# A change to a kernel

A Trainium2 kernel in raw Bass. Each change is traced through the code before it is run; then its result is given, and at the end why.

## The inputs

The reference program's inputs, by name, type and shape:

~~~text
x: float32 [4, 256, 256]
fside_BxSxS_0: float32 [4, 256, 256]
cond_512: float32 [4, 64]
L0_cond_w: float32 [256]
L0_cond_u: float32 [256]
L0_attn_W: float32 [256, 256]
L0_attn_g1: float32 [16]
L0_attn_g2: float32 [16]
L0_attn_g3: float32 [16]
L0_cond2_w: float32 [256]
L0_cond2_u: float32 [256]
L0_ffn_weight: bfloat16 [256, 256]
L0_ffn_bias: bfloat16 [256]
L1_cond_w: float32 [256]
L1_cond_u: float32 [256]
L1_attn_w_q: float32 [256, 256]
L1_attn_w_k: float32 [256, 256]
L1_attn_w_v: float32 [256, 256]
L1_attn_w_o: float32 [256, 256]
L1_cond2_w: float32 [256]
L1_cond2_u: float32 [256]
L1_ffn_w1: float32 [1024, 256]
L1_ffn_w2: float32 [256, 1024]
~~~

## The kernel

This version passes the check below. Parts that the changes do not touch are left out, as marked.

~~~python
from contextlib import ExitStack
import numpy as np
import concourse.bass as bass
from concourse import mybir
ALU = mybir.AluOpType
ACT = mybir.ActivationFunctionType
AX = mybir.AxisListType.X
F32 = mybir.dt.float32
BF16 = mybir.dt.bfloat16
F16 = mybir.dt.float16
UP = 1024.0
FP8 = mybir.dt.float8e4
P = 128
B, T, C = 4, 256, 256
HALF = C // P
TT = T // P
SEG = HALF * T
N = B * SEG
H, D = 16, 16
SLOT = 32
CH = 4
PAIRS = H // 2
LAYERS = 4
HID = 4 * C
EXP30 = float(np.exp(np.float32(30.0)))
ROUND = 12582912.0
EPS_RMS = float(np.finfo(np.float32).eps)
EPS_Q8 = 1e-6
EPS_BIT = 1e-5
BLOCKED = -1e30
QSCALE = float(D) ** -0.5
LOADS = ["ld_k0", "ld_k1", "ld_k2", "ld_k3", "ld_x0", "ld_x1", "ld_x2", "ld_x3", "ld_vec", "ld_cond",
         "ld_ident", "ld_gains", "ld_gcol", "ld_attn0", "ld_ffn0", "ld_attn1", "ld_rope", "ld_w1", "ld_w2"]
STEPS = [
# ... lines 35 to 39 left out
    "gains_done", "ln_bias","qk0_done", "e0_done", "sums_done", "pv0_done", "y0_done", "ytr0_done", "yT0_done",
    "out0_done", "vcols_done", "rows0_done", "turned0_done",
    "amax_done", "w8max_done", "w8bc_done", "w8_done", "xmax_done", "xbc_done", "xq8_done", "ffn0_done", "y8_done",
    "qkproj_done", "vproj_done", "v_ones", "rope_done", "qkp_done", "v1_done", "qtr_done", "qTb_done", "ktr_done",
# ... lines 44 to 49 left out
def build(nc, xT_d, kT_d, vec_d, cond_d, gains_d, gcol_d, attn0_d, ffn0_d, bias0_d, attn1_d, w1_d, w2_d,
          ident_d, rope_d, out_d):
    ctx = ExitStack()
    with ctx:
        def sb(name, shape, dt=F32):
            return ctx.enter_context(nc.sbuf_tensor(name, shape, dt))
        S = {n: ctx.enter_context(nc.semaphore(n)) for n in LOADS + STEPS}
# ... lines 57 to 62 left out
        G = [sb(f"G{l}", [P, N]) for l in range(LAYERS)]
        EU = [sb(f"EU{i}", [P, N]) for i in range(2)]
        DT = [sb(f"DT{i}", [P, N + 8]) for i in range(2)]
        RING = 2
# ... lines 67 to 94 left out
        w8q = sb("w8q", [P, HALF, C], FP8)
        bias8 = sb("bias8", [P, HALF], BF16)
        rope = sb("rope", [P, TT, 2, D])
        kp = sb("kp", [P, 2, 2 * TT * H, SLOT])
        TP = [sb(f"TP{i}", [P, CH, T]) for i in range(4)]
        E = sb("E", [P, 4, 2, 2 * T])
        vt = sb("vt", [P, 3, TT * H, 2 * D])
        rsum = sb("rsum", [P, 2, 4, TT])
        rrec = sb("rrec", [P, 4, 4, TT])
        ytmp = sb("ytmp", [P, TT, 4, D])
        yc = sb("yc", [P, 2, T])
        ytok = sb("ytok", [P, TT, C])
        yT = sb("yT", [P, HALF, T])
        sq = kp[:, 0, TT * H:TT * H + TT * H // 2, :].rearrange("p a b -> p (a b)")
        ss = sb("ss", [P, TT * H])
        rs = sb("rs", [P, TT * H])
        pm = cond[:, 2, 0:B]
        sc8 = cond[:, 2, 8:16]
        wsc = cond[:, 2, 16:24]
        fs = cond[:, 0:2, :].rearrange("p n (a b c) -> p (n a) b c", a=2, b=16)
        def f16(i, half):
            return TP[i][:].rearrange("p c t -> p (c t)").bitcast(F16)[:, half * CH * T:(half + 1) * CH * T] \
                .rearrange("p (c t) -> p c t", c=CH)
        khl, khigh = [f16(i, 0) for i in range(2)], [f16(i, 1) for i in range(2)]
        qhigh, qlow = [f16(2 + i, 0) for i in range(2)], [f16(2 + i, 1) for i in range(2)]
        qT1 = [TP[3], DT[0][:, 0:CH * T].rearrange("p (c t) -> p c t", c=CH)]
        kT1 = [TP[0], TP[1], TP[2]]
        bfv = DT[1][:, 0:2 * CH * T].bitcast(BF16).rearrange("p (n c t) -> p n c t", n=4, c=CH)
        qTb = [bfv[:, 0], bfv[:, 1]]
        kTb = [bfv[:, 2], bfv[:, 3]]
        rot1 = [nf[:, i, :].rearrange("p (h d) -> p h d", d=D) for i in range(2)]
        rot2 = [nb[:, i, :].rearrange("p (h d) -> p h d", d=D) for i in range(2)]
        w1a = G[0][:, :].rearrange("p (h n c) -> p h n c", h=HALF, n=4)
        otile = G[1][:, 0:2 * C].rearrange("p (i c) -> p i c", i=2)
        xq8 = nf[:, 0, :].bitcast(FP8)
        y8 = mv[:, :, :].rearrange("p r c -> p (r c)").bitcast(BF16).rearrange("p (b c) -> p b c", b=B)
        w1f = ek[:, :]
        w2f = ekv[:, :]
        w1q = vf[:, 0:N // 2].bitcast(BF16)
        w2q = vf[:, N // 2:N].bitcast(BF16)
        x3tok = [G[2][:, i * SEG:(i + 1) * SEG].rearrange("p (u c) -> p u c", u=TT) for i in range(B)]
        xrnd = [df[:, i, :].rearrange("p (u c) -> p u c", u=TT) for i in range(2)]
        xqb = [mv[:, i, 0:SEG // 2].bitcast(BF16).rearrange("p (u c) -> p u c", u=TT) for i in range(2)]
        xqT = [db[:, i // 2, (i % 2) * SEG // 2:(i % 2 + 1) * SEG // 2].bitcast(BF16)
               .rearrange("p (u k t) -> p u k t", u=TT, k=HALF) for i in range(B)]
        hrelu = [EU[0][:, i * HID:(i + 1) * HID] for i in range(2)]
        hsq = [EU[1][:, i * HID:(i + 1) * HID] for i in range(2)]
        hqb = [kT[:, i * HID // 2:(i + 1) * HID // 2].bitcast(BF16) for i in range(2)]
        hqT = [kT[:, HID + i * HID // 2:HID + (i + 1) * HID // 2].bitcast(BF16) for i in range(2)]
        PS = ctx.enter_context(nc.psum_tensor("PS", [P, 4, 512], F32))
        PM = ctx.enter_context(nc.psum_tensor("PM", [P, 2, 512], F32))
        PO = ctx.enter_context(nc.psum_tensor("PO", [P, 2, 512], F32))
        def seg(b, lo=0, n=SEG):
            return slice(b * SEG + lo, b * SEG + lo + n)
        def halves(tile):
            return tile[:, 0:N].rearrange("p (b h t) -> p b h t", b=B, h=HALF)
        def wkv_at(n):
            return n // B, n % B, n % RING
        def wkv_slot(p):
            return {0: 0, 3: 1, 6: 2}.get(p % PAIRS, -1)
        def wkv_step(p):
            return B + 3 * (p // PAIRS) + wkv_slot(p)
        def vt_col(buf, row):
            return vt[:, buf, row, :]
        def head_rows(c, g):
            return 4 * c + g
        SLOTS0 = B * PAIRS + 8
        TILES = B * TT
        FFN1_SLOT = [B * PAIRS + 2 + t + (6 if t >= TILES - TT else 0) for t in range(TILES)]
        SLOTS1 = range(-2 * PAIRS, FFN1_SLOT[-1] + 7)
        LEAD = 10
        def max_bank(n):
            return 2 if n >= LEAD or n % 2 == 0 else 0
        def ffn1_tiles(p, lag):
            return [t for t in range(TILES) if FFN1_SLOT[t] + lag == p]
        block = ctx.enter_context(nc.Block())
        @block.sync
        def _(sp):
            for b in range(B):
                sp.dma_start(kT[:, seg(b)], kT_d[:, seg(b)]).then_inc(S[f"ld_k{b}"], 16)
                if b == 0:
                    sp.dma_start(cond[:], cond_d.partition_broadcast(P)).then_inc(S["ld_cond"], 16)
                    sp.dma_start(vec[:], vec_d).then_inc(S["ld_vec"], 16)
            for b in range(B):
                sp.dma_start(xT[:, seg(b)], xT_d[:, seg(b)]).then_inc(S[f"ld_x{b}"], 16)
            sp.dma_start(w0[:], attn0_d).then_inc(S["ld_attn0"], 16)
            sp.dma_start(ident[:], ident_d).then_inc(S["ld_ident"], 16)
            sp.dma_start(gains[:], gains_d.partition_broadcast(P)).then_inc(S["ld_gains"], 16)
            sp.dma_start(gcol[:], gcol_d).then_inc(S["ld_gcol"], 16)
            sp.dma_start(w8[:], ffn0_d).then_inc(S["ld_ffn0"], 16)
            sp.dma_start(bias8[:], bias0_d).then_inc(S["ld_ffn0"], 16)
            sp.dma_start(rope[:], rope_d).then_inc(S["ld_rope"], 16)
            sp.wait_ge(S["a_done"], B)
            sp.dma_start(w1a, attn1_d).then_inc(S["ld_attn1"], 16)
            sp.wait_ge(S["scan_done"], 4 * LAYERS * B)
            sp.wait_ge(S["m_done"], LAYERS * B)
            sp.dma_start(w1f, w1_d).then_inc(S["ld_w1"], 16)
            sp.dma_start(w2f, w2_d).then_inc(S["ld_w2"], 16)
            for t in range(B * TT):
                sp.wait_ge(S["res_done"], t + 1)
                sp.dma_start(out_d[t * P:(t + 1) * P, :], otile[:, t % 2, :]).then_inc(S[f"stored{t % 2}"], 16)
            for i in range(2):
                sp.wait_ge(S[f"stored{i}"], 16 * B * TT // 2)
        @block.gpsimd
        def _(pool):
            count = [0]
            def link(ins):
                count[0] += 1
                ins.then_inc(S["pool_chain"], 1)
                pool.wait_ge(S["pool_chain"], count[0])
            def decay_zero(l):
                pool.wait_ge(S["decay_wide"], l + 1)
                nc.gpsimd.memset(DT[l % 2][:, 0:N + 1:T], 0.0).then_inc(S["decay_tile"], 1)
            def wkv(n):
                l, b, r = wkv_at(n)
                m = EU[l % 2][:, seg(b)]
                pool.wait_ge(S["m_done"], n + 1)
                if n >= RING:
                    pool.wait_ge(S["gate_ready"], n + 1 - RING)
                if n < B:
                    nc.gpsimd.tensor_tensor(mv[:, r], m, vf[:, seg(b)], ALU.mult).then_inc(S["mv_done"], 1)
                else:
                    link(nc.gpsimd.tensor_tensor(mv[:, r], m, vf[:, seg(b)], ALU.mult))
                pool.wait_ge(S["scan_done"], 4 * (n + 1))
                link(nc.gpsimd.tensor_tensor(df[:, r], df[:, r], db[:, r], ALU.add))
                nc.gpsimd.tensor_tensor(df[:, r], df[:, r], m, ALU.add).then_inc(S["den_ready"], 1)
                if n >= B:
                    link(nc.gpsimd.tensor_tensor(nf[:, r], nf[:, r], nb[:, r], ALU.add))
                    nc.gpsimd.tensor_tensor(nf[:, r], nf[:, r], mv[:, r], ALU.add).then_inc(S["num_ready"], 1)
            def v_rows(b):
                pool.wait_ge(S["k0_done"], b + 1)
                if b >= 2:
                    pool.wait_ge(S["pv0_done"], CH * (b - 1))
                nc.gpsimd.tensor_tensor(vt[:, b % 2, :, 0:D], kp[:, b % 2, 0:TT * H, 0:D],
                                        gains[:, 2, None, :].broadcast_to([P, TT * H, D]),
                                        ALU.mult).then_inc(S["v0_done"], 1)
# ... lines 231 to 241 left out
            nc.gpsimd.memset(kp[:, 0], 0.0).then_inc(S["pads_set"], 1)
            wkv(0)
            wkv(1)
            decay_zero(1)
            wkv(2)
            nc.gpsimd.memset(kp[:, 1], 0.0).then_inc(S["pads_set"], 1)
            pool.wait_ge(S["gains_done"], 1)
            v_rows(0)
            wkv(3)
            decay_zero(2)
            nc.gpsimd.memset(ones[:], 1.0).then_inc(S["pads_set"], 1)
            for p in range(B * PAIRS):
                if wkv_slot(p) >= 0:
                    wkv(wkv_step(p))
                if p == 12:
                    decay_zero(3)
# ... lines 258 to 290 left out
        def _(act):
            nc.scalar.preload_act_table_set("exp_and_others")
            def tanh(s, b):
                if s == 0:
                    act.wait_ge(S[f"ld_x{b}"], 16)
                else:
                    act.wait_ge(S["x_done"], B * (s - 1) + b + 1)
                if s == 1:
                    act.wait_ge(S["proj0_done"], b + 1)
                if s == 2:
                    act.wait_ge(S["xq8_done"], b + 1)
                if s == 3:
                    act.wait_ge(S["vproj_done"], b + 1)
                nc.scalar.activation(sg[:, seg(b)], xT[:, seg(b)], ACT.Tanh, scale=0.5).then_inc(S["tanh_done"], 1)
            def eu(l):
                if l >= 2:
                    act.wait_ge(S["den_ready"], B * (l - 1))
                for h in range(HALF):
                    nc.scalar.activation(halves(EU[l % 2])[:, :, h, :], halves(kT)[:, :, h, :], ACT.Exp,
                                         bias=vec[:, 1, l, h:h + 1]).then_inc(S["eu_done"], 1)
            def wkv(n):
                l, b, r = wkv_at(n)
                act.wait_ge(S["den_ready"], n + 1)
                nc.scalar.activation(df[:, r], df[:, r], ACT.Ln, bias=lnmin[:]).then_inc(S["ln_done"], 1)
                act.wait_ge(S["ln_done"], n + 1)
                nc.scalar.activation(df[:, r], df[:, r], ACT.Exp, scale=-1.0).then_inc(S["rec_done"], 1)
            def decay_wide(l):
                act.wait_ge(S["decay_ready"], 1 + LAYERS)
                if l >= 2:
                    act.wait_ge(S["scan_done"], 4 * B * (l - 1))
                nc.scalar.activation(DT[l % 2][:, 0:N].rearrange("p (s t) -> p s t", t=T),
                                     dec[:, l].rearrange("p b h -> p (b h)")[:, :, None]
                                     .broadcast_to([P, B * HALF, T]), ACT.Copy).then_inc(S["decay_wide"], 1)
            for b in range(B):
                act.wait_ge(S[f"ld_k{b}"], 16)
                nc.scalar.activation(ek[:, seg(b)], kT[:, seg(b)], ACT.Exp).then_inc(S["ek_raw"], 1)
                if b == 0:
                    act.wait_ge(S["ld_vec"], 16)
                    nc.scalar.activation(ew[:], vec[:, 0], ACT.Exp).then_inc(S["decay_exp"], 1)
                    act.wait_ge(S["decay_exp"], 1)
                    nc.scalar.activation(dw[:], ew[:], ACT.Exp, scale=-1.0).then_inc(S["decay_exp"], 1)
                    act.wait_ge(S["cond_sum"], 1)
                    nc.scalar.activation(cth[:], csum[:], ACT.Tanh, scale=0.5).then_inc(S["cond_tanh"], 1)
            decay_wide(0)
            eu(0)
            for b in range(B):
                tanh(0, b)
            nc.scalar.preload_act_table_set("natural_log_exp_and_others")
            act.wait_ge(S["ln_bias"], 1)
            wkv(0)
            decay_wide(1)
            eu(1)
            def rms(b):
                act.wait_ge(S["proj0_done"], b + 1)
                if b >= 1:
                    act.wait_ge(S["ss0_done"], b)
                act.wait_ge(S["pads_set"], 2)
                nc.scalar.activation(sq, PM[:, 0, :], ACT.Square).then_inc(S["sq0_done"], 1)
                act.wait_ge(S["ss0_done"], b + 1)
                if b >= 1:
                    act.wait_ge(S["k0_done"], b)
                act.wait_ge(S["pads_set"], 3)
                nc.scalar.activation(rs[:], ss[:], ACT.Ln, scale=1.0 / D, bias=epsc[:]).then_inc(S["rs0_done"], 1)
                act.wait_ge(S["rs0_done"], 2 * b + 1)
                nc.scalar.activation(rs[:], rs[:], ACT.Exp, scale=-0.5).then_inc(S["rs0_done"], 1)
            def kT_copy(b):
                act.wait_ge(S["ktr0_done"], b + 1)
                if b >= 2:
                    act.wait_ge(S["qk0_done"], PAIRS * (b - 1))
                rows = PM[:].rearrange("p k (c t) -> p (k c) t", t=T)
                nc.scalar.activation(khigh[b % 2], rows, ACT.Copy).then_inc(S["kT0_done"], 1)
                nc.scalar.activation(qhigh[b % 2], rows, ACT.Copy, scale=gq[:]).then_inc(S["kT0_done"], 1)
            def yT_copy(b, turned, used, done):
                act.wait_ge(S[turned], b + 1)
                if b >= 1:
                    act.wait_ge(S[used], b)
                nc.scalar.activation(yT[:], PM[:, 1, :].rearrange("p (h t) -> p h t", h=HALF),
                                     ACT.Copy).then_inc(S[done], 1)
            def rows_copy(q, ready, used, done):
                act.wait_ge(S[ready], q + 1)
                if q >= 2:
                    act.wait_ge(S[used], q - 1)
                nc.scalar.activation(yc[:, q % 2], PO[:, q % 2, 0:T], ACT.Copy).then_inc(S[done], 1)
            wkv(1)
            rms(0)
            wkv(2)
            act.wait_ge(S["gains_done"], 1)
            kT_copy(0)
            for p in range(SLOTS0):
                b, j = divmod(p, PAIRS)
                if p < B * PAIRS:
                    act.wait_ge(S["qk0_done"], p + 1)
                    if p >= 4:
                        act.wait_ge(S["pv0_done"], (p - 4) // 2 + 1)
                    nc.scalar.activation(E[:, p % 4], PS[:, 2 * (p % 2):2 * (p % 2) + 2, :], ACT.Exp,
                                         bias=negc[:], scale=escale[:]).then_inc(S["e0_done"], 1)
                if p == 0:
                    wkv(3)
                    decay_wide(2)
                if 1 <= p <= B * PAIRS and wkv_slot(p - 1) >= 0:
                    wkv(wkv_step(p - 1))
                if p % 2 == 0 and 0 <= p // 2 - 2 < B * CH:
                    rows_copy(p // 2 - 2, "pv0_done", "turned0_done", "rows0_done")
                if j == 2 and b + 1 < B:
                    rms(b + 1)
                if j == 5 and b + 1 < B:
                    kT_copy(b + 1)
                if j == 6 and 1 <= b:
                    yT_copy(b - 1, "ytr0_done", "out0_done", "yT0_done")
                if p == 5:
                    eu(2)
                if p == 12:
                    decay_wide(3)
                if p == 14:
                    eu(3)
            for b in range(B):
                tanh(1, b)
            for b in range(B):
                act.wait_ge(S["ffn0_done"], b + 1)
                nc.scalar.activation(y8[:, b], PS[:, b, :], ACT.Copy, scale=sc8[:, 5:6]).then_inc(S["y8_done"], 1)
            def weight_round(n):
                act.wait_ge(S["wscale_done"], 1)
                w = (w1f, w2f)[n]
                nc.scalar.activation(w, w, ACT.Copy, scale=wsc[:, 4 + n:5 + n],
                                     bias=ROUND).then_inc(S["wround_done"], 1)
            def hqT_copy(t):
                act.wait_ge(S["hqtr_done"], t + 1)
                if t >= 2:
                    act.wait_ge(S["ffn1_done"], t - 1)
                nc.scalar.activation(hqT[t % 2], PO[:, 0, :].bitcast(BF16), ACT.Copy,
                                     bias=-128.0).then_inc(S["hqT_done"], 1)
            def square(t):
                act.wait_ge(S["relu_done"], t + 1)
                if t >= 2:
                    act.wait_ge(S["hq_done"], t - 1)
                nc.scalar.activation(hsq[t % 2], hrelu[t % 2], ACT.Square).then_inc(S["sqr_done"], 1)
            def x3_copy(b):
                act.wait_ge(S["tok_done"], b + 1)
                nc.scalar.activation(x3tok[b], PM[:, 1, :].rearrange("p (u c) -> p u c", u=TT),
                                     ACT.Copy).then_inc(S["x3_done"], 1)
            for p in SLOTS1:
                b, j = p // PAIRS, p % PAIRS
                for t in ffn1_tiles(p, 4):
                    hqT_copy(t)
                if j == 0 and b + 2 < B:
                    tanh(2, b + 2)
                if j == 0 and 2 <= b <= B + 1:
                    tanh(3, b - 2)
                if j == 3 and 2 <= b <= B + 1:
                    x3_copy(b - 2)
                for t in ffn1_tiles(p, 1):
                    square(t)
                if 0 <= p < B * PAIRS:
                    if p >= 4:
                        act.wait_ge(S["pv1_done"], (p - 4) // 2 + 1)
                    for i in range(2):
                        act.wait_ge(S["s1_done"], 2 * p + i + 1)
                        nc.scalar.activation(E[:, p % 4, i, 0:384], PS[:, i, 0:384], ACT.Exp,
                                             scale=QSCALE).then_inc(S["e1_done"], 1)
                if p % 2 == 0 and 0 <= p // 2 - 2 < B * CH:
                    rows_copy(p // 2 - 2, "pv1_done", "turned1_done", "rows1_done")
                if j == 1 and b + 2 < B:
                    bb = b + 2
                    if bb == 0:
                        act.wait_ge(S["pv0_done"], B * CH)
                    act.wait_ge(S["vproj_done"], bb + 1)
                    if bb >= 3:
                        act.wait_ge(S["pv1_done"], CH * (bb - 2))
                    nc.scalar.activation(vt[:, bb % 3, :, 0:D], PM[:, 0, :].rearrange("p (h d) -> p h d", d=D),
                                         ACT.Copy).then_inc(S["v1_done"], 1)
                if j == 6 and 1 <= b <= B:
                    yT_copy(b - 1, "ytr1_done", "out1_done", "yT1_done")
                if j == 2 and b + 2 < B:
                    bb = b + 2
# ... lines 465 to 486 left out
        def _(dve):
            count = [0]
            def link(ins):
                count[0] += 1
                ins.then_inc(S["dve_chain"], 1)
                dve.wait_ge(S["dve_chain"], count[0])
            def gate(n):
                l, b, r = wkv_at(n)
                if n < B:
                    link(nc.vector.tensor_tensor(nf[:, r], nf[:, r], nb[:, r], ALU.add))
                    dve.wait_ge(S["mv_done"], n + 1)
                    link(nc.vector.tensor_tensor(nf[:, r], nf[:, r], mv[:, r], ALU.add))
                else:
                    dve.wait_ge(S["num_ready"], n + 1 - B)
                dve.wait_ge(S["rec_done"], n + 1)
                nc.vector.scalar_tensor_tensor(G[l][:, seg(b)], df[:, r], 1e8, nf[:, r], ALU.min, ALU.mult).then_inc(S["gate_ready"], 1)
            def wkv(n):
                l, b, r = wkv_at(n)
                m = EU[l % 2][:, seg(b)]
                if l == 0:
                    dve.wait_ge(S["ek_raw"], b + 1)
                    dve.wait_ge(S["decay_ready"], 1)
                    link(nc.vector.tensor_scalar(vf[:, seg(b)], kT[:, seg(b)], fb[:, b:b + 1], None, ALU.mult))
                    link(nc.vector.tensor_scalar(ek[:, seg(b)], ek[:, seg(b)], EXP30, None, ALU.min))
                    nc.vector.tensor_tensor(ekv[:, seg(b)], ek[:, seg(b)], vf[:, seg(b)],
                                            ALU.mult).then_inc(S["ekv_done"], 1)
                dve.wait_ge(S["eu_done"], HALF * (l + 1))
                nc.vector.scalar_tensor_tensor(m, m, EXP30, ek[:, seg(b)], ALU.min,
                                               ALU.subtract).then_inc(S["m_done"], 1)
                if n >= RING:
                    dve.wait_ge(S["gate_ready"], n + 1 - RING)
                dve.wait_ge(S["decay_tile"], l + 1)
                dve.wait_ge(S["ekv_done"], b + 1)
                fwd = DT[l % 2][:, seg(b)]
                bwd = DT[l % 2][:, seg(b, 1)][:, ::-1]
                for out, src, back in ((df, ek, False), (db, ek, True), (nf, ekv, False), (nb, ekv, True)):
                    s = src[:, seg(b)]
                    nc.vector.tensor_tensor_scan(out[:, r][:, ::-1] if back else out[:, r], bwd if back else fwd,
                                                 s[:, ::-1] if back else s, 0.0, ALU.mult,
                                                 ALU.add).then_inc(S["scan_done"], 1)
                if n >= 1:
                    gate(n - 1)
            def gated(s, b):
                dve.wait_ge(S["tanh_done"], B * s + b + 1)
                dve.wait_ge(S["gate_ready"], B * s + b + 1)
                nc.vector.scalar_tensor_tensor(sg[:, seg(b)], sg[:, seg(b)], 1.0, G[s][:, seg(b)], ALU.add,
                                               ALU.mult).then_inc(S["a_done"], 1)
            def normed(b):
                dve.wait_ge(S["sq0_done"], b + 1)
                nc.vector.tensor_reduce(ss[:], sq.rearrange("p (h d) -> p h d", d=D), AX, ALU.add).then_inc(S["ss0_done"], 1)
                dve.wait_ge(S["rs0_done"], 2 * b + 2)
                dve.wait_ge(S["pads_set"], 3)
                if b >= 2:
                    dve.wait_ge(S["ktr0_done"], b - 1)
                    dve.wait_ge(S["v0_done"], b - 1)
                for n in range(2):
                    ins = nc.vector.scalar_tensor_tensor(kp[:, b % 2, 0:TT * H, n * D:(n + 1) * D],
                                                         PM[:, 0, :].rearrange("p (h d) -> p h d", d=D), UP,
                                                         rs[:, :, None].broadcast_to([P, TT * H, D]),
                                                         ALU.mult, ALU.mult)
                ins.then_inc(S["k0_done"], 1)
            def low_parts(b):
                dve.wait_ge(S["kT0_done"], 2 * b + 2)
                rows = PM[:].rearrange("p k (c t) -> p (k c) t", t=T)
                nc.vector.scalar_tensor_tensor(khl[b % 2], khigh[b % 2], gcol[:, 2:3], rows, ALU.mult,
                                               ALU.add).then_inc(S["qT0_done"], 1)
                nc.vector.scalar_tensor_tensor(qlow[b % 2], rows, gq[:], qhigh[b % 2], ALU.mult,
                                               ALU.subtract).then_inc(S["qT0_done"], 1)
            def residual(done, n, s, b):
                dve.wait_ge(S[done], n)
                nc.vector.tensor_tensor(xT[:, seg(b)], PM[:, 1, :], xT[:, seg(b)], ALU.add).then_inc(S["x_done"], 1)
            dve.wait_ge(S["ld_cond"], 16)
            nc.vector.tensor_reduce(csum[:], cond[:], AX, ALU.add).then_inc(S["cond_sum"], 1)
            wkv(0)
            dve.wait_ge(S["ld_gains"], 16)
            dve.wait_ge(S["ld_gcol"], 16)
            dve.wait_ge(S["cond_sum"], 1)
            link(nc.vector.tensor_tensor(gg, gains[:, 0], gains[:, 1], ALU.mult))
            link(nc.vector.tensor_reduce(gmax[:], gg, AX, ALU.max, apply_absolute_value=True))
            link(nc.vector.tensor_scalar(gmax[:], gmax[:], 1e-30, None, ALU.max))
            nc.vector.tensor_scalar(negc[:], gmax[:], -(D ** 0.5), None, ALU.mult)
            nc.vector.tensor_scalar(escale[:], gmax[:], D ** -0.5 / UP ** 2, None, ALU.mult)
            link(nc.vector.reciprocal(gq[:], gmax[:]))
            link(nc.vector.tensor_scalar(gq[:], gq[:], gcol[:, 0:1], gcol[:, 1:2], ALU.mult, ALU.mult))
            nc.vector.tensor_scalar(gains[:, 2], gains[:, 2], 1 / UP, None, ALU.mult).then_inc(S["gains_done"], 1)
            wkv(1)
            gated(0, 0)
            wkv(2)
            normed(0)
            wkv(3)
            low_parts(0)
            def sums(p):
                q = p // 2
                dve.wait_ge(S["e0_done"], p + 1)
                ins = nc.vector.tensor_reduce(rsum[:, q % 2, 2 * (p % 2):2 * (p % 2) + 2, :],
                                              E[:, p % 4].rearrange("p i (v t) -> p i v t", v=TT), AX, ALU.add)
                ins.then_inc(S["sums_done"], 1)
            def v_over_sums(q):
                b, c = divmod(q, CH)
                dve.wait_ge(S["sums_done"], 2 * q + 2)
                link(nc.vector.reciprocal(rrec[:, q % 4], rsum[:, q % 2]))
                if c == 0:
                    dve.wait_ge(S["v0_done"], b + 1)
                rows = vt[:, b % 2].rearrange("p (v h) e -> p v h e", v=TT)[:, :, 4 * c:4 * c + 4, :]
                nc.vector.tensor_tensor(rows[:, :, :, D:2 * D], rows[:, :, :, 0:D],
                                        rrec[:, q % 4].rearrange("p g v -> p v g")[:, :, :, None]
                                        .broadcast_to([P, TT, 4, D]), ALU.mult).then_inc(S["vcols_done"], 1)
            def group_out(q):
                b, c = divmod(q, CH)
                rows = PO[:, q % 2, T:2 * T].rearrange("p (u g e) -> p u g e", u=TT, g=4)
                dve.wait_ge(S["turned0_done"], q + 1)
                if q >= 1:
                    dve.wait_ge(S["y0_done"], q)
                link(nc.vector.tensor_tensor(ytmp[:], rows[:, :, :, 0:D],
                                             rrec[:, q % 4].rearrange("p g u -> p u g")[:, :, :, None]
                                             .broadcast_to([P, TT, 4, D]), ALU.mult))
                if b >= 1 and c == 0:
                    dve.wait_ge(S["ytr0_done"], b)
                nc.vector.tensor_tensor(ytok[:, :, c * 64:(c + 1) * 64].rearrange("p u (g d) -> p u g d", g=4),
                                        rows[:, :, :, D:2 * D], ytmp[:], ALU.add).then_inc(S["y0_done"], 1)
            for p in range(SLOTS0):
                b, j = divmod(p, PAIRS)
                if p < B * PAIRS and wkv_slot(p) >= 0:
                    wkv(wkv_step(p))
                if p == B * PAIRS:
                    gate(LAYERS * B - 1)
                if 1 <= p <= B * PAIRS:
                    sums(p - 1)
                if p % 2 == 0 and 0 <= p // 2 - 1 < B * CH:
                    v_over_sums(p // 2 - 1)
                if p % 2 == 0 and 0 <= p // 2 - 3 < B * CH:
                    group_out(p // 2 - 3)
                if j == 0 and b + 1 < B:
                    gated(0, b + 1)
                if j == 2 and b + 1 < B:
                    normed(b + 1)
                if j == 5 and b + 1 < B:
                    low_parts(b + 1)
                if j == 7 and b >= 1:
                    residual("out0_done", b, 0, b - 1)
                if p == 2:
                    dve.wait_ge(S["ld_ffn0"], 32)
                    dve.wait_ge(S["ld_ident"], 16)
                    link(nc.vector.tensor_copy(identb[:], ident[:]))
                    nc.vector.tensor_reduce(sc8[:, 0:1], w8[:].rearrange("p h c -> p (h c)"), AX, ALU.max,
                                            apply_absolute_value=True).then_inc(S["w8max_done"], 1)
            for b in range(B):
                gated(1, b)
                dve.wait_ge(S["a_done"], B + b + 1)
                link(nc.vector.tensor_reduce(pm[:, b:b + 1], sg[:, seg(b)], AX, ALU.max, apply_absolute_value=True))
            nc.vector.tensor_reduce(sc8[:, 1:2], pm[:], AX, ALU.max).then_inc(S["xmax_done"], 1)
            dve.wait_ge(S["xbc_done"], 1)
            link(nc.vector.tensor_reduce(sc8[:, 2:4], PM[:, 0, 0:2 * P].rearrange("p (n q) -> p n q", n=2), AX, ALU.max))
            link(nc.vector.tensor_scalar(sc8[:, 2:4], sc8[:, 2:4], EPS_Q8, None, ALU.max))
            link(nc.vector.tensor_tensor(sc8[:, 5:6], sc8[:, 2:3], sc8[:, 3:4], ALU.mult))
            link(nc.vector.reciprocal(sc8[:, 6:8], sc8[:, 2:4]))
            nc.vector.tensor_scalar(w8q[:], w8[:], sc8[:, 6:7], None, ALU.mult,
                                    saturate=False).then_inc(S["w8_done"], 1)
            for b in range(B):
                nc.vector.tensor_scalar(xq8[:, seg(b)], sg[:, seg(b)], sc8[:, 7:8], None,
                                        ALU.mult, saturate=False).then_inc(S["xq8_done"], 1)
            for b in range(B):
                dve.wait_ge(S["y8_done"], b + 1)
                for h in range(HALF):
                    link(nc.vector.tensor_scalar(y8[:, b, h * T:(h + 1) * T], y8[:, b, h * T:(h + 1) * T],
                                                 bias8[:, h:h + 1], None, ALU.add))
                nc.vector.tensor_tensor(xT[:, seg(b)], xT[:, seg(b)], y8[:, b], ALU.add).then_inc(S["x_done"], 1)
            def rotary(b, u):
                ps = PM[:, u, :].rearrange("p (h d) -> p h d", d=D)
                dve.wait_ge(S["qkproj_done"], TT * b + u + 1)
                if b >= 1:
                    dve.wait_ge(S["qkp_done"], 2 * (TT * (b - 1) + u + 1))
                rows, hd = 2 * H, D // 2
                link(nc.vector.tensor_tensor(rot1[u], ps, rope[:, u, 0, None, :].broadcast_to([P, rows, D]), ALU.mult))
                link(nc.vector.tensor_tensor(rot2[u][:, :, 0:hd], ps[:, :, hd:D],
                                             rope[:, u, 1, None, 0:hd].broadcast_to([P, rows, hd]), ALU.mult))
                nc.vector.tensor_tensor(rot2[u][:, :, hd:D], ps[:, :, 0:hd],
                                        rope[:, u, 1, None, hd:D].broadcast_to([P, rows, hd]),
                                        ALU.mult).then_inc(S["rope_done"], 1)
            def negmax(n):
                b, j = divmod(n, PAIRS)
                dve.wait_ge(S["mx_mm_done"], n + 1)
                if j == 0:
                    dve.wait_ge(S["qtr_done"], b + 1)
                for u, (lo, hi) in enumerate(((0, P), (P, 3 * P))):
                    at0 = max_bank(n)
                    nc.vector.tensor_reduce(kp[:, b % 2, u * H + 2 * j:u * H + 2 * j + 2, D], PS[:, at0:at0 + 2, lo:hi], AX,
                                            ALU.max, negate=True).then_inc(S["negmax_done"], 1)
            def heads_out(q):
                b, c = divmod(q, CH)
                rows = PO[:, q % 2, T:2 * T].rearrange("p (u g e) -> p u g e", u=TT, g=4)
                dve.wait_ge(S["turned1_done"], q + 1)
                link(nc.vector.reciprocal(rrec[:, q % 4].rearrange("p g u -> p u g"), rows[:, :, :, D]))
                if b >= 1 and c == 0:
                    dve.wait_ge(S["ytr1_done"], b)
                nc.vector.tensor_tensor(ytok[:, :, c * 64:(c + 1) * 64].rearrange("p u (g d) -> p u g d", g=4),
                                        rows[:, :, :, 0:D],
                                        rrec[:, q % 4].rearrange("p g u -> p u g")[:, :, :, None]
                                        .broadcast_to([P, TT, 4, D]), ALU.mult).then_inc(S["y1_done"], 1)
            def weight_abs():
                dve.wait_ge(S["ld_w1"], 16)
                link(nc.vector.tensor_reduce(wsc[:, 0:1], w1f, AX, ALU.add, apply_absolute_value=True))
                dve.wait_ge(S["ld_w2"], 16)
                nc.vector.tensor_reduce(wsc[:, 1:2], w2f, AX, ALU.add,
                                        apply_absolute_value=True).then_inc(S["wabs_done"], 1)
            def weight_scale():
                dve.wait_ge(S["wsum_done"], 1)
                link(nc.vector.tensor_scalar(wsc[:, 2:4], PO[:, 1, 0:2], 1.0 / (HID * C), EPS_BIT, ALU.mult,
                                             ALU.max))
                nc.vector.reciprocal(wsc[:, 4:6], wsc[:, 2:4]).then_inc(S["wscale_done"], 1)
            def weight_ternary(n):
                w, q = ((w1f, w1q), (w2f, w2q))[n]
                dve.wait_ge(S["wround_done"], n + 1)
                link(nc.vector.tensor_scalar(q, w, -ROUND, 1.0, ALU.add, ALU.min))
                nc.vector.tensor_scalar(q, q, -1.0, None, ALU.max).then_inc(S["wq_done"], 1)
# ... lines 702 to 718 left out
            def xqT_copy(b):
                dve.wait_ge(S["xqtr_done"], b + 1)
                nc.vector.tensor_copy(xqT[b].rearrange("p u k t -> p (u k t)"),
                                      PM[:, 0, 0:SEG // 2].bitcast(BF16)).then_inc(S["xqT_done"], 1)
            def relu(t):
                b, u = divmod(t, TT)
                f = fs[:, b]
                dve.wait_ge(S["hid_done"], t + 1)
                if t >= 2:
                    dve.wait_ge(S["sqr_done"], t - 1)
                nc.vector.tensor_scalar(hrelu[t % 2], PS[:, 2 * (t % 2):2 * (t % 2) + 2, :], 0.0, None, ALU.max,
                                        ALU.max, accum_out=f[:, 6, u:u + 1]).then_inc(S["relu_done"], 1)
            def row_scales(t):
                b, u = divmod(t, TT)
                f = fs[:, b, :, u:u + 1]
                dve.wait_ge(S["relu_done"], t + 1)
                link(nc.vector.tensor_tensor(f[:, 7], f[:, 6], f[:, 6], ALU.mult))
                link(nc.vector.tensor_scalar(f[:, 8], f[:, 7], f[:, 5], EPS_BIT, ALU.mult, ALU.max))
                link(nc.vector.reciprocal(f[:, 9], f[:, 8]))
                link(nc.vector.tensor_scalar(f[:, 10], f[:, 9], f[:, 5], 127.0, ALU.mult, ALU.mult))
                link(nc.vector.tensor_scalar(f[:, 11], f[:, 8], wsc[:, 3:4], 1.0 / 127.0, ALU.mult, ALU.mult))
            def hidden_q(t):
                b, u = divmod(t, TT)
                dve.wait_ge(S["sqr_done"], t + 1)
                if t >= 2:
                    dve.wait_ge(S["hqtr_done"], t - 1)
                nc.vector.tensor_scalar(hqb[t % 2], hsq[t % 2], fs[:, b, 10, u:u + 1], 128.0, ALU.mult,
                                        ALU.add).then_inc(S["hq_done"], 1)
            def final(t):
                b, u = divmod(t, TT)
                dve.wait_ge(S["ffn1_done"], t + 1)
                dve.wait_ge(S["x3_done"], b + 1)
                if t >= 2:
                    dve.wait_ge(S[f"stored{t % 2}"], 16 * (t // 2))
                nc.vector.scalar_tensor_tensor(otile[:, t % 2], PO[:, 1, u * C:(u + 1) * C], fs[:, b, 11, u:u + 1], x3tok[b][:, u],
                                               ALU.mult, ALU.add).then_inc(S["res_done"], 1)
            for p in SLOTS1:
# ... lines 756 to 782 left out
                if j == 7 and 1 <= b <= B:
                    residual("out1_done", b, 2, b - 1)
                if p == 8:
                    weight_abs()
# ... lines 787 to 789 left out
        def _(pe):
            def project0(b):
                pe.wait_ge(S["a_done"], b + 1)
                if b == 0:
                    pe.wait_ge(S["ld_attn0"], 16)
                else:
                    pe.wait_ge(S["qT0_done"], 2 * b)
                for u in range(TT):
                    for k in range(HALF):
                        ins = nc.tensor.matmul(PM[:, 0, u * C:(u + 1) * C], sg[:, seg(b, k * T + u * P, P)],
                                               w0[:, 0, k, :], start=(k == 0), stop=(k == HALF - 1))
                ins.then_inc(S["proj0_done"], 1)
            def turn(b, first, done, wait):
                for s, n in wait:
                    pe.wait_ge(S[s], n)
                for c in range(CH):
                    for u in range(TT):
                        src = kp[:, b % 2, first + u * H + 4 * c:first + u * H + 4 * c + 4, :]
                        at = (c % 2) * T + u * P
                        ins = nc.tensor.transpose(PM[:, c // 2, at:at + P], src.rearrange("p g s -> p (g s)"), ident[:])
                ins.then_inc(S[done], 1)
            def scores0(p):
                b, j = divmod(p, PAIRS)
                c = j // 2
                if j == 0:
                    pe.wait_ge(S["qT0_done"], 2 * b + 2)
                if p >= 2:
                    pe.wait_ge(S["e0_done"], p - 1)
                for u in range(TT):
                    for i in range(2):
                        r = SLOT * (2 * (j % 2) + i)
                        for n, q in enumerate((qhigh, qlow)):
                            ins = nc.tensor.matmul(PS[:, 2 * (p % 2) + i, u * T:(u + 1) * T],
                                                   khl[b % 2][r:r + SLOT, c, u * P:(u + 1) * P],
                                                   q[b % 2][r:r + SLOT, c, :], start=(n == 0), stop=(n == 1))
                ins.then_inc(S["qk0_done"], 1)
            def values0(q):
                b, c = divmod(q, CH)
                pe.wait_ge(S["vcols_done"], q + 1)
                if q >= 2:
                    pe.wait_ge(S["y0_done"], q - 1)
                for v in range(TT):
                    for g in range(4):
                        ins = nc.tensor.matmul(PO[SLOT * g:SLOT * (g + 1), q % 2, 0:T], vt[:, b % 2, v * H + 4 * c + g, :],
                                               E[:, (2 * q + g // 2) % 4, g % 2, v * T:(v + 1) * T],
                                               start=(v == 0), stop=(v == TT - 1))
                ins.then_inc(S["pv0_done"], 1)
            def turn_rows(q, ready, done):
                pe.wait_ge(S[ready], q + 1)
                for u in range(TT):
                    ins = nc.tensor.transpose(PO[:, q % 2, T + u * P:T + (u + 1) * P], yc[:, q % 2, u * P:(u + 1) * P],
                                              ident[:])
                ins.then_inc(S[done], 1)
            def turn_y(b, done, wait):
                for s, n in wait:
                    pe.wait_ge(S[s], n)
                for h in range(HALF):
                    for u in range(TT):
                        ins = nc.tensor.transpose(PM[:, 1, h * T + u * P:h * T + (u + 1) * P],
                                                  ytok[:, u, h * P:(h + 1) * P], ident[:])
                ins.then_inc(S[done], 1)
            def project_out(w, ready, n, done):
                pe.wait_ge(S[ready], n)
                for o in range(HALF):
                    for k in range(HALF):
                        ins = nc.tensor.matmul(PM[:, 1, o * T:(o + 1) * T], w[:, k, o * P:(o + 1) * P], yT[:, k, :],
                                               start=(k == 0), stop=(k == HALF - 1))
                ins.then_inc(S[done], 1)
            project0(0)
            pe.wait_ge(S["ld_ident"], 16)
            turn(0, 0, "ktr0_done", [("k0_done", 1)])
            for p in range(SLOTS0):
                b, j = divmod(p, PAIRS)
                if p < B * PAIRS:
                    scores0(p)
                if p % 2 == 1 and 0 <= (p - 5) // 2 < B * CH:
                    turn_rows((p - 5) // 2, "rows0_done", "turned0_done")
                if p % 2 == 1 and 0 <= (p - 3) // 2 < B * CH:
                    values0((p - 3) // 2)
                if j == 1 and b + 1 < B:
                    project0(b + 1)
                if j == 4 and b + 1 < B:
                    turn(b + 1, 0, "ktr0_done", [("k0_done", b + 2)] + ([("x_done", b - 1)] if b >= 2 else []))
                if j == 5 and b >= 1:
                    turn_y(b - 1, "ytr0_done", [("y0_done", CH * b), ("qT0_done", 2 * min(b + 2, B))])
                if j == 6 and b >= 1:
                    project_out(w0[:, 1], "yT0_done", b, "out0_done")
            pe.wait_ge(S["w8max_done"], 1)
            pe.wait_ge(S["xmax_done"], 1)
            for n in range(2):
                ins = nc.tensor.matmul(PM[:, 0, n * P:(n + 1) * P], sc8[:, n:n + 1].broadcast_to([P, P]), ident[:],
                                       start=True, stop=True)
            ins.then_inc(S["xbc_done"], 1)
            pe.wait_ge(S["w8_done"], 1)
            for b in range(B):
                pe.wait_ge(S["xq8_done"], b + 1)
                for o in range(HALF):
                    for k in range(HALF):
                        ins = nc.tensor.matmul(PS[:, b, o * T:(o + 1) * T], w8q[:, k, o * P:(o + 1) * P],
                                               xq8[:, seg(b, k * T, T)], start=(k == 0), stop=(k == HALF - 1))
                ins.then_inc(S["ffn0_done"], 1)
            def project_qk(b):
                pe.wait_ge(S["a_done"], 2 * B + b + 1)
                if b == 0:
                    pe.wait_ge(S["ld_attn1"], 16)
                if b == 1:
                    pe.wait_ge(S["kT1_done"], 1)
                if b >= 2:
                    pe.wait_ge(S["qT1_done"], b - 1)
                for u in range(TT):
                    for k in range(HALF):
                        ins = nc.tensor.matmul(PM[:, u, :], sg[:, seg(b, k * T + u * P, P)],
                                               w1a[:, k, 0:2, :].rearrange("p n c -> p (n c)"),
                                               start=(k == 0), stop=(k == HALF - 1))
                    ins.then_inc(S["qkproj_done"], 1)
            def project_v(b):
                pe.wait_ge(S["rope_done"], TT * b + 1)
                for u in range(TT):
                    for k in range(HALF):
                        ins = nc.tensor.matmul(PM[:, 0, u * C:(u + 1) * C], sg[:, seg(b, k * T + u * P, P)],
                                               w1a[:, k, 2, :], start=(k == 0), stop=(k == HALF - 1))
                ins.then_inc(S["vproj_done"], 1)
            MASKED, SHIFTED = D + 2, D + 1
            def maxima(n):
                b, j = divmod(n, PAIRS)
                c = j // 2
                if j == 0:
                    pe.wait_ge(S["kTb_done"], b + 1)
                    pe.wait_ge(S["qTb_done"], b + 1)
                if n == 0:
                    pe.wait_ge(S["y8_done"], B)
                elif n >= 2:
                    pe.wait_ge(S["negmax_done"], 2 * (n if n > LEAD else n - 1))
                at0 = max_bank(n)
                q, k = qTb[b % 2], kTb[b % 2]
                for i in range(2):
                    r = SLOT * (2 * (j % 2) + i)
                    for at, u, v, rows in ((0, 0, 0, MASKED), (P, 1, 0, D), (2 * P, 1, 1, MASKED)):
                        ins = nc.tensor.matmul(PS[:, at0 + i, at:at + P], q[r:r + rows, c, u * P:(u + 1) * P],
                                               k[r:r + rows, c, v * P:(v + 1) * P], start=True, stop=True)
                ins.then_inc(S["mx_mm_done"], 1)
            def scores1(p):
                b, j = divmod(p, PAIRS)
                c = j // 2
                if j == 0:
                    pe.wait_ge(S["qT1_done"], b + 1)
                if p == 0:
                    pe.wait_ge(S["y8_done"], B)
                if p == 0:
                    pe.wait_ge(S["negmax_done"], 2 * LEAD)
                q, k = qT1[b % 2], kT1[b % 3]
                for i in range(2):
# ... lines 942 to 977 left out
            def turn_x(b):
                pe.wait_ge(S["xqb_done"], b + 1)
                for u in range(TT):
                    for k in range(HALF):
                        at = (u * HALF + k) * P
                        ins = nc.tensor.transpose(PM[:, 0, 0:SEG // 2].bitcast(BF16)[:, at:at + P],
                                                  xqb[b % 2][:, u, k * P:(k + 1) * P], identb[:])
                ins.then_inc(S["xqtr_done"], 1)
# ... lines 986 to 1001 left out
            def turn_hidden(t):
                pe.wait_ge(S["hq_done"], t + 1)
                if t == 0:
                    pe.wait_ge(S["y1_done"], B * CH)
                if t >= 1:
                    pe.wait_ge(S["hqT_done"], t)
                for k in range(HID // P):
                    ins = nc.tensor.transpose(PO[:, 0, :].bitcast(BF16)[:, k * P:(k + 1) * P],
                                              hqb[t % 2][:, k * P:(k + 1) * P], identb[:])
                ins.then_inc(S["hqtr_done"], 1)
            def down(t):
                u = t % TT
                pe.wait_ge(S["hqT_done"], t + 1)
                if t >= 1:
                    pe.wait_ge(S["res_done"], t)
                for k in range(HID // P):
                    ins = nc.tensor.matmul(PO[:, 1, u * C:(u + 1) * C], hqT[t % 2][:, k * P:(k + 1) * P], w2q[:, k * C:(k + 1) * C],
                                           start=(k == 0), stop=(k == HID // P - 1))
                ins.then_inc(S["ffn1_done"], 1)
# ... lines 1021 to 1062 left out
def _channel_major(a):
    return np.ascontiguousarray(a.transpose(2, 0, 1).reshape(HALF, P, B, T).transpose(1, 2, 0, 3)).reshape(P, N)
def _by_rows(a, k):
    return a.reshape(k, P, -1).transpose(1, 0, 2)
def _rope_tables():
    t = np.arange(T, dtype=np.float32)
    inv = (np.float32(1.0) / np.float32(10000.0) ** (np.arange(0, D, 2, dtype=np.float32) / np.float32(D)))
    f = np.outer(t, inv.astype(np.float32)).astype(np.float32)
    cos, sin = np.cos(f), np.sin(f)
    both = np.stack([np.concatenate([cos, cos], 1), np.concatenate([-sin, sin], 1)], 1)
    return np.ascontiguousarray(both.reshape(TT, P, 2, D).transpose(1, 0, 2, 3).astype(np.float32))
def kernel(x, fside_BxSxS_0, cond_512, L0_cond_w, L0_cond_u, L0_attn_W, L0_attn_g1, L0_attn_g2, L0_attn_g3,
# ... lines 1075 to 1078 left out
    A = np.asarray
# ... lines 1080 to 1103 left out
    args = [nc.dram_tensor("in_" + n, a.shape, mybir.dt.from_np(a.dtype), kind="ExternalInput").ap() for n, a in data.items()]
    out = nc.dram_tensor("out", (B * T, C), F32, kind="ExternalOutput").ap()
# ... lines 1106 to 1109 left out
~~~

## The check

Each version is built for the chip and then run in the instruction-level simulator with its race detector on. The run must end, and the outputs must be finite and agree with the reference within bounds. A version can fail by a data race, a semaphore race, a deadlock, NaN or inf, wrong values, a read of memory that it has not written, or a refusal by the build. The simulator fills memory that was never written with NaN and refuses most reads of bytes that still belong to an earlier tile.

## Change 1, to the kernel above

~~~diff
--- before.py
+++ after.py
@@ -158,7 +158,7 @@
             return vt[:, buf, row, :]
         def head_rows(c, g):
             return 4 * c + g
-        SLOTS0 = B * PAIRS + 8
+        SLOTS0 = B * PAIRS + 9
         TILES = B * TT
         FFN1_SLOT = [B * PAIRS + 2 + t + (6 if t >= TILES - TT else 0) for t in range(TILES)]
         SLOTS1 = range(-2 * PAIRS, FFN1_SLOT[-1] + 7)
@@ -378,6 +378,8 @@
             kT_copy(0)
             for p in range(SLOTS0):
                 b, j = divmod(p, PAIRS)
+                if 2 <= p < B * PAIRS + 2 and wkv_slot(p - 2) >= 0:
+                    wkv(wkv_step(p - 2))
                 if p < B * PAIRS:
                     act.wait_ge(S["qk0_done"], p + 1)
                     if p >= 4:
@@ -387,15 +389,13 @@
                 if p == 0:
                     wkv(3)
                     decay_wide(2)
-                if 1 <= p <= B * PAIRS and wkv_slot(p - 1) >= 0:
-                    wkv(wkv_step(p - 1))
                 if p % 2 == 0 and 0 <= p // 2 - 2 < B * CH:
                     rows_copy(p // 2 - 2, "pv0_done", "turned0_done", "rows0_done")
                 if j == 2 and b + 1 < B:
                     rms(b + 1)
                 if j == 5 and b + 1 < B:
                     kT_copy(b + 1)
-                if j == 6 and 1 <= b:
+                if j == 7 and 1 <= b <= B:
                     yT_copy(b - 1, "ytr0_done", "out0_done", "yT0_done")
                 if p == 5:
                     eu(2)
@@ -606,8 +606,8 @@
                                         rows[:, :, :, D:2 * D], ytmp[:], ALU.add).then_inc(S["y0_done"], 1)
             for p in range(SLOTS0):
                 b, j = divmod(p, PAIRS)
-                if p < B * PAIRS and wkv_slot(p) >= 0:
-                    wkv(wkv_step(p))
+                if j == 6 and b + 1 < B:
+                    low_parts(b + 1)
                 if p == B * PAIRS:
                     gate(LAYERS * B - 1)
                 if 1 <= p <= B * PAIRS:
@@ -620,10 +620,10 @@
                     gated(0, b + 1)
                 if j == 2 and b + 1 < B:
                     normed(b + 1)
-                if j == 5 and b + 1 < B:
-                    low_parts(b + 1)
-                if j == 7 and b >= 1:
-                    residual("out0_done", b, 0, b - 1)
+                if j == 0 and b >= 2:
+                    residual("out0_done", b - 1, 0, b - 2)
+                if p < B * PAIRS and wkv_slot(p) >= 0:
+                    wkv(wkv_step(p))
                 if p == 2:
                     dve.wait_ge(S["ld_ffn0"], 32)
                     dve.wait_ge(S["ld_ident"], 16)
@@ -870,9 +870,9 @@
                     project0(b + 1)
                 if j == 4 and b + 1 < B:
                     turn(b + 1, 0, "ktr0_done", [("k0_done", b + 2)] + ([("x_done", b - 1)] if b >= 2 else []))
-                if j == 5 and b >= 1:
+                if j == 6 and 1 <= b <= B:
                     turn_y(b - 1, "ytr0_done", [("y0_done", CH * b), ("qT0_done", 2 * min(b + 2, B))])
-                if j == 6 and b >= 1:
+                if j == 7 and 1 <= b <= B:
                     project_out(w0[:, 1], "yT0_done", b, "out0_done")
             pe.wait_ge(S["w8max_done"], 1)
             pe.wait_ge(S["xmax_done"], 1)
~~~

### Trace

1. The hunks in order.
- `SLOTS0` goes from 40 to 41, so p=40 (b=5, j=0) is a new trip.
- ACT `wkv(wkv_step(p - 2))` runs at the head of slots 2..33, replacing the p-1 call after the exp (`df`, `den_ready`, `ln_done`, `rec_done`).
- ACT `yT_copy` moves from j=6 to j=7 with `b <= B` (PM bank 1, `yT`).
- DVE `low_parts` moves from j=5 to the head of j=6 (PM banks 0 and 1, `khl`, `qlow`, `qT0_done`).
- DVE `wkv` moves after `normed`, and `residual` goes from j=7 to j=0 of the next batch (PM bank 1, `xT`, `x_done`).
- PE `turn_y` goes from j=5 to 6 and `project_out` from j=6 to 7 (PM bank 1).

2. Trip counts. PE `turn_y` runs at p=14, 22, 30, 38 with b=1..4, for batches 0..3; `project_out` runs at 15, 23, 31, 39. ACT `yT_copy` runs at 15, 23, 31, 39. DVE `residual` runs at 16, 24, 32, 40 with b=2..5, waits `out0_done` 1..4, and handles segments 0..3. All four residuals exist, so `tanh(1, 3)` gets its `x_done` 4. At p=40 `rows_copy` gives q=18 and `group_out` 17, both outside 16; PE does nothing there.

3. ACT `wkv`. Slots 0, 3, 6 of each batch give steps 4, 5, 6 | 7, 8, 9 | 10, 11, 12 | 13, 14, 15. ACT runs them at p=2, 5, 8, 10, 13, 16, 18, 21, 24, 26, 29, 32. Step 15 falls at 32, inside `p < B * PAIRS + 2`. None is lost, and `wkv(3)` stays at p=0, so `ln_done` and `rec_done` still count in step order.

4. Does a DVE gate wait on an ACT step that comes too late? `gate(n - 1)` closes DVE `wkv(n)` and waits `rec_done` n.
- DVE p=0: `gate(3)` needs ACT `wkv(3)` at p=0, which precedes the p=2 work.
- DVE p=3: `gate(4)` needs ACT p=2, whose `den_ready` 5 comes from Pool after `scan_done` 20, incremented by DVE `wkv(4)` at p=0.
- DVE p=6: `gate(5)` needs the head of ACT p=5. ACT p=4 needs `pv0_done` 1, which comes from PE p=3 after `vcols_done` 1 at DVE p=2.
- DVE p=8: `gate(6)` needs the head of ACT p=8. ACT p=7 waits `qk0_done` 8 and `pv0_done` 2; the latter is PE p=5 after `vcols_done` 2 at DVE p=4.
- DVE p=32: `gate(15)` needs the head of ACT p=32, with scans from DVE p=30. ACT p=31 needs `pv0_done` 14 (DVE p=28) and `ytr0_done` 3 (step 6).
No cycle is found here.

5. `low_parts(1)` at DVE p=6 waits `kT0_done` 4: ACT p=5, then PE `turn` p=4, then `k0_done` 2 at DVE p=2. `scores0(8)` wants `qT0_done` 4, set in DVE p=6. `project0(2)` at PE p=9 wants the same 4 before overwriting PM bank 0. The copies into `khigh` and `qhigh` for batch 2 keep `qk0_done` >= 8, and `low_parts` follows them through `kT0_done`, so the double buffer is protected.

6. Suspicion: a deadlock at p=14. `group_out(4)` runs at DVE p=14 and waits `ytr0_done` 1. PE `turn_y(0)`, also p=14, waits `("y0_done", CH * b)` = 4 and `qT0_done` 6. `y0_done` 4 is `group_out(3)` at DVE p=12. `qT0_done` 6 is `low_parts(2)`, which stands at the head of DVE p=14, before `group_out(4)`. Its `kT0_done` 6 is ACT p=13, fed by PE p=12. PE reaches `turn_y(0)` after `scores0(14)`, which needs `e0_done` 13. The order therefore holds. At p=22 the case is `qT0_done` 8 from the head of the slot, then `group_out(8)` on `ytr0_done` 2. At p=30 `y0_done` 12 comes from DVE p=28 and 8 is already met.

7. The output path across engines. ACT p=15 does exp 15 on `qk0_done` 16, then waits `ytr0_done` 1 from PE p=14. PE p=15 issues scores, turn and values before its `project_out`; `values0(6)` needs `vcols_done` 7 from DVE p=14, reachable by step 6. Its `turn_rows(5)` needs ACT p=14's row copy. Then `project_out` waits `yT0_done` 1, and DVE `residual` at p=16 waits `out0_done` 1. ACT's head of p=16 needs only `den_ready` 10, scanned at DVE p=14, so `gate(9)` at DVE p=16 follows the residual without a cycle.

8. PM bank 1, which `project_out` now holds for longer. Does `turn(3)` at PE p=20 overwrite batch 0's projection before it is read? It carries `x_done` >= 1, the residual at DVE p=16. `turn(2)` at p=12 precedes any projection. `turn_y(0)` and `turn_y(1)` write bank 1 only after `qT0_done` 6 and 8, hence after `kT_copy` and `low_parts` finish reading. `project_out` overwrites after `yT0_done`, set by the reader.

9. At p=30 no `turn` intervenes. `turn_y(2)` waits `y0_done` 12; its increment is on `group_out(11)` at DVE p=28, after the residual at p=24. The Trainium skill states in its PSUM page that VectorE's queue is strict FIFO, and its VectorE page has the next op start only once the pipe is empty, barring unheld pairs. `group_out` additionally waits `link` increments between the two, and several instructions separate them. At p=38 `y0_done` 16 is DVE p=36, after the residual at 32. These reads are ordered before the overwrites.

10. `yT` and `ytok`: `yT_copy` b>=1 waits `out0_done` b, so the matmuls reading `yT` are done. `group_out` with c=0 still waits `ytr0_done`. `xT` segment b is read by `tanh(0, b)` before `gated`, long before its residual.

11. DVE `wkv` behind `gated`: `gated(0, 1)` at p=0 needs `gate_ready` 2, from `wkv(2)` before the loop; p=8 needs 3 (`wkv(3)`); p=16 needs 4, `gate(3)` in p=0. `v_over_sums` waits `v0_done` at p=2, 10, 18, 26, none a `wkv` slot, so Pool is not held by a cycle there. Pool's remaining `v_rows` placement is not printed.

12. `decay_wide(3)` at ACT p=12 needs `scan_done` 32, DVE p=8. `eu(2)` at p=5 needs `den_ready` 4, `eu(3)` at 14 needs 8, from DVE p=8. DVE `wkv(8)` at p=11 and `wkv(12)` at p=22 find them. The ring slot of `df` is rewritten only after `gate_ready` n-1, so ACT's later in-place pass stays covered.

13. No operand or shape changes and no space grows. The riskiest access is PE's transposes into PM bank 1 at p=14 against `low_parts(2)` and `group_out(4)`; the `qT0_done` wait, met at the head of DVE p=14, closes it. The forecast is a pass, with the unprinted Pool lines the main residue.

Verdict before the run: it passes the check (chance of passing: 88 in 100).

### Result

The version passed the check.

## Why change 1 passed

A near version deadlocked:

~~~text
DeadlockException: Deadlock detected!
simulate(): machine quiescent with 37 timeline(s) still parked — deadlock:
  core 0 I-1300: parked on SemWait { wait: SyncWait { sync_type: semaphore, id: 159, ant_name: Some("ytr0_done"), wait_mode: sem_ge_imm, wait_value: Some(1), wait_reg: None }, receive_overhead_ns: 7 }
  core 0 I-207: parked on SemWait { wait: SyncWait { sync_type: semaphore, id: 132, ant_name: Some("m_done"), wait_mode: sem_ge_imm, wait_value: Some(10), wait_reg: None }, receive_overhead_ns: 8 }
[cut]
~~~

From that version to this one:

~~~diff
--- before.py
+++ after.py
@@ -607,4 +607,6 @@
             for p in range(SLOTS0):
                 b, j = divmod(p, PAIRS)
+                if j == 6 and b + 1 < B:
+                    low_parts(b + 1)
                 if p == B * PAIRS:
                     gate(LAYERS * B - 1)
@@ -619,6 +621,4 @@
                 if j == 2 and b + 1 < B:
                     normed(b + 1)
-                if j == 6 and b + 1 < B:
-                    low_parts(b + 1)
                 if j == 0 and b >= 2:
                     residual("out0_done", b - 1, 0, b - 2)
~~~

The easiest place to break is slot 14. DVE `group_out(4)` (b=1, c=0) runs `dve.wait_ge(S["ytr0_done"], b)`, value 1. PE increments that in `turn_y(0)`, which first waits `("qT0_done", 2 * min(b + 2, B))`, value 6, met only by DVE `low_parts(2)`. Printing `if j == 6 and b + 1 < B: low_parts(b + 1)` at the head of the slot places that increment ahead of the wait in VectorE's queue, so the cycle never closes.

The near version had `low_parts` below `group_out` in the same slot. DVE then waited for PE, and PE for a `low_parts(2)` still queued behind that wait. The message's `ytr0_done` at 1 fits `group_out(4)`; ACT `yT_copy(0)` also waits for 1, but in slot 15 ACT first waits `qk0_done` 16, which PE cannot raise while it stands at `turn_y(0)` in slot 14, so the parked instruction is DVE's. `m_done` at 10 fits Pool `wkv(9)`, whose producer, DVE `wkv(9)`, stands later in slot 14.

In the kernel before the change, `low_parts(2)` stood in slot 13, ahead of `group_out(4)` in slot 14. The rule, that a wait must not precede on its own in-order queue the increment it depends on, comes from the code plus the strict FIFO stated in the Trainium skill's PSUM page.

On a chip. No chip run of this version is shown, and a pass in the simulator leaves that open.

The trace in hindsight. The forecast was right. Step 6 decided it: it asked about a deadlock at p=14, counted `qT0_done` 6 and `ytr0_done` 1, and closed it with `low_parts(2)` at the head of the slot, the very placement the near version lacked. The recounts hold: `turn_y` at 14, 22, 30, 38; `residual` at 16, 24, 32, 40; `scan_done` 32 at p=8. No step's conclusion is false, but step 13 is loose: `group_out(4)` reads `PO` and writes `ytok`, not PM bank 1, and its own `ytr0_done` wait orders it against the transposes. Step 11 rested on the left-out placement of Pool's `v_rows`; the pass settles that doubt for the simulator.

To carry over. When calls are moved within or between slots of a hand-scheduled kernel, follow each wait on an in-order queue through the other engine back to its increments, and check that none of them stands later on the waiting queue, even within one slot.
